# A change to a kernel

A Trainium2 kernel in raw Bass. Each change is traced through the code before it is run; then its result is given, and at the end why.

## The inputs

From the reference program:

~~~python
kernel_name = 'mk_gnn_resnorm_d1_gnn_r64_1eed80'
_drawn_inputs = setup_inputs
def setup_inputs(seed: int=0):
    np.random.seed(seed)
    _w = jnp.asarray
    def _rec_inputs():
        import jax
        import jax.numpy as jnp
        _gk = jax.random.key(seed)
        x = -0.0006008 + 1.001 * jax.random.normal(jax.random.fold_in(_gk, 1), (100000, 128), jnp.float32)
        src = jax.random.randint(jax.random.fold_in(_gk, 2), (50000,), 0, 100000, jnp.int32)
        dst = jax.random.randint(jax.random.fold_in(_gk, 3), (50000,), 0, 100000, jnp.int32)
        _o = jnp.argsort(dst, stable=True)
        src = src[_o]
        dst = dst[_o]
        edge_attr_64 = -0.000128692 + 0.999872 * jax.random.normal(jax.random.fold_in(_gk, 12), (50000, 64), jnp.float32)
        return (x, src, dst, edge_attr_64)
    x, src, dst, edge_attr_64 = _rec_inputs()
    def _L0_gnn_setup():
        import jax, jax.numpy as jnp
        import numpy as np
        N_NODES = 20000
        N_EDGES = 10000
        D_NODE = 128
        D_EDGE = 64
        D_OUT = 128
        key = jax.random.key(seed)
        ks = jax.random.split(key, 7)
        feats_node = jax.random.normal(ks[0], (N_NODES, D_NODE), dtype=jnp.float32)
        feats_edge = jax.random.normal(ks[1], (N_EDGES, D_EDGE), dtype=jnp.float32)
        Wn = 0.5 * jax.random.normal(ks[2], (D_OUT, D_NODE), dtype=jnp.float32)
        We = 0.5 * jax.random.normal(ks[3], (D_OUT, D_EDGE), dtype=jnp.float32)
        Wa = 0.5 * jax.random.normal(ks[4], (1, 3 * D_OUT), dtype=jnp.float32)
        src = jax.random.randint(ks[5], (N_EDGES,), 0, N_NODES, dtype=jnp.int32)
        dst = jax.random.randint(ks[6], (N_EDGES,), 0, N_NODES, dtype=jnp.int32)
        return {'feats_node': feats_node, 'feats_edge': feats_edge, 'Wn': Wn, 'We': We, 'Wa': Wa, 'src': src, 'dst': dst}
    _L0_gnn_all = _L0_gnn_setup()
    _L0_gnn_in = {k: v for k, v in _L0_gnn_all.items() if k in ('Wn', 'We', 'Wa')}
    del _L0_gnn_all
    return {'x': x, 'src': src, 'dst': dst, 'edge_attr_64': edge_attr_64, 'L0_gnn_Wn': _L0_gnn_in['Wn'], 'L0_gnn_We': _L0_gnn_in['We'], 'L0_gnn_Wa': _L0_gnn_in['Wa']}
def setup_inputs(seed=0):
    import zlib
    import numpy as np
    out = dict(_drawn_inputs(seed))
    spreads = {}
    factors = {}
    for name, (base, spread) in spreads.items():
        noise = np.random.default_rng([zlib.crc32(name.encode()), seed]).standard_normal(out[name].shape)
        drawn = base * np.exp(spread * noise) if base else spread * noise
        out[name] = jnp.asarray(drawn.astype(out[name].dtype))
    for name, factor in factors.items():
        out[name] = (out[name] * factor).astype(out[name].dtype)
    return out
~~~

## The kernel

This version passes the check below. Parts that the changes do not touch are left out, as marked.

~~~python
import numpy as np
import concourse.bass as bass
from concourse import mybir
from contextlib import ExitStack
fp32 = mybir.dt.float32
i32 = mybir.dt.int32
ALU = mybir.AluOpType
ACT = mybir.ActivationFunctionType
AX = mybir.AxisListType
P = 128
STEP = 16
RUN = 200
K = 32
Q = 4
QG = K // Q
RING = 3
BIG = 1e38
EPS = 1e-5
SLOPE = 0.2
def gnn_layer(nc, x, src, dst, edge, Wn, We, Wa, out):
    N, D = x.shape
    E, DE = edge.shape
    NT = -(-N // P)
    LAST = N - (NT - 1) * P
    NB = -(-NT // P)
    GF = NT // K
    TT = NT - GF * K
    TQ = -(-TT // Q)
    LOOPS = (GF - 2) // RING
    WR = (E - P) // STEP + 1
    WR16 = WR // 16 * 16
    NR = E // RUN
    assert E % RUN == 0 and E % STEP == 0 and (E - P) % STEP == 0 and D == P and TT > 0
    EP = E // P
    CH = 39
    NCH = EP // CH
    ER = E - EP * P
    assert EP % CH == 0
    windows_src = nc.dram_tensor("windows_src", (WR, P), i32, kind="Internal").ap()
    windows_dst = nc.dram_tensor("windows_dst", (WR, P), i32, kind="Internal").ap()
    windows_edge = nc.dram_tensor("windows_edge", (WR, P), fp32, kind="Internal").ap()
    edge_score = nc.dram_tensor("edge_score", (E,), fp32, kind="Internal").ap()
    tile_rows = nc.dram_tensor("tile_rows", (NB * P, 2 * P + 2), fp32, kind="Internal").ap()
    def overlapped(a, rows, first=0):
        return bass.AP(tensor=a.tensor, offset=first * STEP, ap=[[STEP, rows], [1, P]])
    ctx = ExitStack()
    with ctx:
        def sb(name, shape, dt=fp32):
            return ctx.enter_context(nc.sbuf_tensor(name, shape, dt))
        def pb(name):
            return ctx.enter_context(nc.psum_tensor(name, [P, 512], fp32))
        def sem(name):
            return ctx.enter_context(nc.semaphore(name))
# ... lines 54 to 56 left out
        node_iota = sb("node_iota", [P, P])
        first_i = sb("first_i", [P, NB], i32)
        first = sb("first", [P, NB])
# ... lines 60 to 93 left out
        we = sb("we", [P, DE])
        wa = sb("wa", [P, 3])
        wn_t = sb("wn_t", [D, P])
        v_src = sb("v_src", [P, D])
        v_dst = sb("v_dst", [D, P])
        v_edge = sb("v_edge", [P, DE])
        edge_in = sb("edge_in", [P, 2, CH, DE])
        edge_rest = sb("edge_rest", [P, DE])
        score = sb("score", [P, EP])
        score_rest = sb("score_rest", [P, 1])
        minus_half = sb("minus_half", [P, Q])
        x_ring = sb("x_ring", [P, RING, K, D])
        rows_ring = sb("rows_ring", [K, RING, 2 * P + 2])
        index_ring = sb("index_ring", [P, RING, K], i32)
        rel_ring = sb("rel_ring", [P, RING, K])
        a_cols = sb("a_cols", [P, RING, K])
        b_cols = sb("b_cols", [P, RING, K])
        ab_cols = sb("ab_cols", [P, RING, K])
        w_cols = sb("w_cols", [P, RING, K])
        x_t = sb("x_t", [D, 2, Q * P])
        select = sb("select", [P, 2, Q * P])
        gather_t = sb("gather_t", [D, 2, Q * P])
        y_ring = sb("y_ring", [P, 4, Q * D])
        junk_a = sb("junk_a", [P, 4, Q, D], mybir.dt.bfloat16)
        junk_b = sb("junk_b", [P, 4, Q, P], mybir.dt.bfloat16)
        pen = sb("pen", [K, P + 1])
        zt = sb("zt", [K, P])
        z = sb("z", [K, P])
        m_run = sb("m_run", [K, P])
        m_seg = sb("m_seg", [K, P])
        z_sub = sb("z_sub", [K, P])
        ex = sb("ex", [K, P])
        s_run = sb("s_run", [K, P])
        s_seg = sb("s_seg", [K, P])
        s_inv = sb("s_inv", [K, P])
        alpha = sb("alpha", [K, P])
        bn6 = sb("bn6", [P, 2, Q, 6])
        mean_var = sb("mean_var", [P, 2, Q, 2])
        minus_mean = sb("minus_mean", [P, 2, Q])
        var_eps = sb("var_eps", [P, 2, Q])
        rstd = sb("rstd", [P, 2, Q])
        shift = sb("shift", [P, 2, Q])
        xt_bank = pb("xt_bank")
        b_bank = [pb(f"b_bank{i}") for i in range(2)]
        g_bank = [pb(f"g_bank{i}") for i in range(2)]
        y_bank = [pb(f"y_bank{i}") for i in range(2)]
        row_bank = pb("row_bank")
        pivots_in = sem("pivots_in")
# ... lines 142 to 157 left out
        with nc.Block() as block:
            @block.sync
            def _(sp):
                sp.dma_start(pivots_i[:, :], dst.rearrange("(a b) -> b a", b=RUN)[0:1, :],
                             allow_slow_non_contiguous=True).then_inc(pivots_in, 16)
                for table, a in ((windows_dst, dst), (windows_src, src)):
                    sp.dma_start(table[0:WR16, :], overlapped(a, WR16)).then_inc(tables_out, 16)
                    sp.dma_start(table[WR16:WR, :], overlapped(a, WR - WR16, WR16)).then_inc(tables_out, 16)
                sp.wait_ge(tables_out, 64)
            @block.gpsimd
            def _(pool):
                nc.gpsimd.iota(first_i[:, :], pattern=[[P * P, NB]], base=0, channel_multiplier=P).then_inc(iotas, 1)
                nc.gpsimd.iota(node_iota_i[:, :], pattern=[[1, P]], base=0, channel_multiplier=0).then_inc(iotas, 1)
                nc.gpsimd.memset(ident[:, :], 0.0).then_inc(iotas, 1)
                nc.gpsimd.memset(minus_half[:, :], -0.5)
                pool.wait_ge(iotas, 3)
                nc.gpsimd.affine_select(out=ident[:, :], in_=ident[:, :], compare_op=ALU.not_equal, fill=1.0,
                                        base=0, pattern=[[-1, P]], channel_multiplier=1).then_inc(iotas, 1)
                pool.wait_ge(run_ready, 1)
                for b in range(NB):
                    pool.indirect_dma_start(
                        out=runs[:, b, :], out_offset=None, in_=dst.rearrange("(a b) -> a b", b=RUN),
                        in_offset=bass.IndirectOffsetOnAxis(ap=run_i[:, b:b + 1], axis=0)).then_inc(runs_in, 16)
                pool.wait_ge(start_ready, 1)
                pool.wait_ge(tables_out, 64)
                for table, win, arrived in ((windows_src, win_src, win_src_in), (windows_dst, win_dst, win_dst_in)):
                    for b in range(NB):
                        pool.indirect_dma_start(
                            out=win[:, b, :], out_offset=None, in_=table[:, :],
                            in_offset=bass.IndirectOffsetOnAxis(ap=start_k[:, b:b + 1], axis=0)).then_inc(arrived, 16)
            @block.tensor
            def _(pe):
                pe.wait_ge(consts, 1)
                nc.tensor.matmul(row_bank[:, 0:NR], ones[0:1, :], pivots[0:1, :], start=True, stop=True).then_inc(pivots_bc, 1)
                pe.wait_ge(iotas, 4)
                n = 0
                for ready, rows in ((src_f_ready, src_f), (rel_ready, rel)):
                    pe.wait_ge(ready, 1)
                    for b in range(NB):
                        if n >= 4:
                            pe.wait_ge(cols_sb, n - 3)
                        bank = (g_bank + y_bank)[n % 4]
                        nc.tensor.transpose(bank[:, 0:P], rows[:, b, :], ident[:, :]).then_inc(cols_ps, 1)
                        n += 1
                pe.wait_ge(tally_ready, 1)
                nc.tensor.matmul(row_bank[0:1, 0:2], ones[:, 0:1], tally[:, :], start=True, stop=True).then_inc(tally_ps, 1)
            @block.scalar
            def _(act):
                for n in range(2 * NB):
                    act.wait_ge(cols_ps, n + 1)
                    bank = (g_bank + y_bank)[n % 4]
                    to = src_cols[:, n, :] if n < NB else rel_cols[:, (n - NB) * P:(n - NB + 1) * P]
                    nc.scalar.activation(to, bank[:, 0:P], ACT.Copy).then_inc(cols_sb, 1)
            @block.vector
            def _(v):
                steps = [0]
                def chain(ins):
                    steps[0] += 1
                    ins.then_inc(dve, 1)
                    v.wait_ge(dve, steps[0])
                nc.vector.memset(ones[:, :], 1.0)
                v.wait_ge(pivots_in, 16)
                nc.vector.tensor_copy(pivots[:, :], pivots_i[:, :]).then_inc(consts, 1)
                v.wait_ge(iotas, 2)
                nc.vector.tensor_copy(node_iota[:, :], node_iota_i[:, :])
                chain(nc.vector.tensor_copy(first[:, :], first_i[:, :]))
                v.wait_ge(pivots_bc, 1)
                chain(nc.vector.tensor_tensor(
                    below[:, :, 0:NR], row_bank[:, 0:NR].rearrange("p (b n) -> p b n", b=1).to_broadcast([P, NB, NR]),
                    first[:, :].rearrange("p (b n) -> p b n", n=1).to_broadcast([P, NB, NR]), ALU.is_lt))
                chain(nc.vector.tensor_reduce(count[:, :], below[:, :, 0:NR], axis=AX.X, op=ALU.add))
                chain(nc.vector.tensor_scalar(run_f[:, :], count[:, :], -1.0, 0.0, ALU.add, ALU.max))
                nc.vector.tensor_copy(run_i[:, :], run_f[:, :]).then_inc(run_ready, 1)
                v.wait_ge(runs_in, 16 * NB)
                chain(nc.vector.tensor_tensor(
                    below[:, :, 0:RUN], runs[:, :, :],
                    first[:, :].rearrange("p (b n) -> p b n", n=1).to_broadcast([P, NB, RUN]), ALU.is_lt))
                chain(nc.vector.tensor_reduce(count[:, :], below[:, :, 0:RUN], axis=AX.X, op=ALU.add))
                chain(nc.vector.scalar_tensor_tensor(out=start_f[:, :], in0=run_f[:, :], scalar=float(RUN),
                                                     in1=count[:, :], op0=ALU.mult, op1=ALU.add))
                chain(nc.vector.tensor_copy(start_i[:, :], start_f[:, :]))
                shift_bits = STEP.bit_length() - 1
                chain(nc.vector.tensor_single_scalar(start_r[:, :], start_i[:, :], shift_bits, op=ALU.arith_shift_right))
                nc.vector.tensor_single_scalar(start_k[:, :], start_r[:, :], float(WR - 1), op=ALU.min).then_inc(start_ready, 1)
                v.wait_ge(win_src_in, 16 * NB)
                nc.vector.tensor_copy(src_f[:, :, :], win_src[:, :, :]).then_inc(src_f_ready, 1)
                v.wait_ge(win_dst_in, 16 * NB)
                nc.vector.tensor_tensor(
                    rel[:, :, :], win_dst[:, :, :],
                    first[:, :].rearrange("p (b n) -> p b n", n=1).to_broadcast([P, NB, P]), ALU.subtract).then_inc(rel_ready, 1)
                v.wait_ge(rel_ready, 1)
                nc.vector.memset(same[:, :, 0:P + 2], 0.0)
                chain(nc.vector.tensor_single_scalar(in_tile[:, :, :], rel[:, :, :], 0.0, op=ALU.is_ge))
                chain(nc.vector.tensor_tensor(same[:, :, 1:P], rel[:, :, 1:P], rel[:, :, 0:P - 1], ALU.is_equal))
                chain(nc.vector.tensor_tensor(desc[:, :, 1:P], rel[:, :, 1:P], rel[:, :, 0:P - 1], ALU.is_lt))
                chain(nc.vector.scalar_tensor_tensor(out=hit[:, :, :], in0=rel[:, :, :], scalar=float(P),
                                                     in1=in_tile[:, :, :], op0=ALU.is_lt, op1=ALU.mult))
                nc.vector.tensor_reduce(tally[:, 0:1], hit[:, :, :], axis=AX.XY, op=ALU.add)
                nc.vector.tensor_reduce(tally[:, 1:2], desc[:, :, 1:P], axis=AX.XY, op=ALU.add).then_inc(tally_ready, 1)
                v.wait_ge(tally_ps, 1)
                chain(nc.vector.tensor_copy(verdict[:, :], row_bank[0:1, 0:2]))
                chain(nc.vector.tensor_single_scalar(verdict[:, 1:2], verdict[:, 1:2], 0.0, op=ALU.is_equal))
                chain(nc.vector.scalar_tensor_tensor(out=regular[:, :], in0=verdict[:, 0:1], scalar=float(E),
                                                     in1=verdict[:, 1:2], op0=ALU.is_equal, op1=ALU.mult))
# ... lines 262 to 284 left out
        g_ps = sem("g_ps")
        g_sb = sem("g_sb")
        y_ps = sem("y_ps")
        stats_ready = sem("stats_ready")
        pow_done = sem("pow_done")
        rstd_ready = sem("rstd_ready")
        normed = sem("normed")
        stored = [sem(f"stored{i}") for i in range(4)]
        ab_ready = sem("ab_ready")
        ab_row = sem("ab_row")
        rowstep = sem("rowstep")
        ROWSTEPS = 8
        sub_ready = sem("sub_ready")
        ex_ready = sem("ex_ready")
        alpha_ready = sem("alpha_ready")
        alpha_col = sem("alpha_col")
        w_ready = sem("w_ready")
        bn_step = sem("bn_step")
        def at_least(eng, sem, value):
            if not isinstance(value, int) or value > 0:
                eng.wait_ge(sem, value)
        class Group:
            def __init__(self, i, slot):
                self.i, self.slot = i, slot
                self.n = i * RING + slot
                self.tail = isinstance(i, int) and self.n == GF
                self.sizes = [min(Q, TT - Q * s) for s in range(TQ)] if self.tail else [Q] * QG
                self.tiles = sum(self.sizes)
            def exists(self):
                return not isinstance(self.i, int) or self.n <= GF
            def after(self, k):
                s = self.slot + k
                return Group(self.i + s // RING, s % RING)
        def over_groups(eng, body):
            for n in range(RING):
                body(Group(0, n))
            with eng.Fori(1, LOOPS) as i:
                for slot in range(RING):
                    body(Group(i, slot))
            for n in range(LOOPS * RING, GF + 1):
                body(Group(n // RING, n % RING))
        def load_x(sp, g):
            rows = g.tiles if not g.tail else g.tiles - 1
            sp.dma_start(x_ring[:, g.slot, 0:rows, :],
                         x[bass.ds(g.n * (K * P), rows * P), :].rearrange("(k p) d -> p k d", p=P)).then_inc(x_in[g.slot], 16)
            if g.tail:
                sp.wait_ge(x_zero, 1)
                sp.dma_start(x_ring[0:LAST, g.slot, rows, :], x[N - LAST:N, :]).then_inc(x_in[g.slot], 16)
        def load_rows(sp, g):
            sp.dma_start(rows_ring[:, g.slot, :], tile_rows[bass.ds(g.n * K, K), :]).then_inc(rows_in[g.slot], 16)
        def x_count(g):
            return (g.i + 1) * 16 + (16 if g.tail else 0)
        def fast_sync(sp):
# ... lines 338 to 341 left out
            for c in range(NCH):
                if c >= 2:
                    sp.wait_ge(edge_used, c - 1)
                sp.dma_start(edge_in[:, c % 2, :, :], edge_v[:, c * CH:(c + 1) * CH, :]).then_inc(edge_arrived[c % 2], 16)
                if c == 1:
                    sp.dma_start(edge_rest[0:ER, :], edge[EP * P:E, :]).then_inc(edge_rest_in, 16)
# ... lines 348 to 356 left out
            sp.dma_start(windows_edge[WR16:WR, :], overlapped(edge_score, WR - WR16, WR16)).then_inc(table_out, 16)
            sp.wait_ge(win_edge_in, 16 * NB)
            sp.dma_start(tile_v[:, :, P + 2:2 * P + 2], win_edge[:, :, :]).then_inc(same_out, 16)
            sp.wait_ge(same_out, 32)
            load_rows(sp, Group(0, 0))
            load_rows(sp, Group(0, 1))
            def body(g):
                ahead = g.after(2)
                if ahead.exists():
                    at_least(sp, y_ps, QG * g.n)
                    at_least(sp, alpha_ready, g.n)
                    load_x(sp, ahead)
                    load_rows(sp, ahead)
                for s, tiles in enumerate(g.sizes):
                    at_least(sp, normed, QG * g.n + s + 1)
                    row = (g.n * K + s * Q) * P
                    whole = tiles - 1 if g.tail and s == TQ - 1 else tiles
                    sp.dma_start(out[bass.ds(row, whole * P), :].rearrange("(k p) d -> p k d", p=P),
                                 y_ring[:, s % 4, 0:whole * D].rearrange("p (k d) -> p k d", d=D)).then_inc(stored[s % 4], 16)
                    if whole < tiles:
                        sp.dma_start(out[N - LAST:N, :],
                                     y_ring[0:LAST, s % 4, whole * D:tiles * D]).then_inc(stored[s % 4], 16)
            over_groups(sp, body)
            uses = [0] * 4
            for n in range(GF + 1):
                for s in range(TQ if n == GF else QG):
                    uses[s % 4] += 16
            uses[(TQ - 1) % 4] += 16
            for k in range(4):
                sp.wait_ge(stored[k], uses[k])
        def fast_gpsimd(pool):
            def gather(g, s):
                if s == 0:
                    nc.gpsimd.tensor_copy(index_ring[:, g.slot, 0:g.tiles],
                                          src_cols[:, :, :].rearrange("p b q -> p (b q)")[:, bass.ds(g.n * K, g.tiles)]
                                          ).then_inc(index_ready, 1)
                    pool.wait_ge(index_ready, g.n + 1)
                for k in range(s * Q, s * Q + g.sizes[s]):
                    pool.indirect_dma_start(
                        out=src_rows[:, g.slot, k, :], out_offset=None, in_=x[:, :],
                        in_offset=bass.IndirectOffsetOnAxis(ap=index_ring[:, g.slot, k:k + 1], axis=0)
                    ).then_inc(src_in[g.slot][s], 16)
            tail = Group(GF // RING, GF % RING)
            for n in range(2):
                for s in range(QG):
                    gather(Group(0, n), s)
                if n == 0:
                    pool.wait_ge(table_out, 32)
                    for b in range(NB):
                        pool.indirect_dma_start(
                            out=win_edge[:, b, :], out_offset=None, in_=windows_edge[:, :],
                            in_offset=bass.IndirectOffsetOnAxis(ap=start_k[:, b:b + 1], axis=0)).then_inc(win_edge_in, 16)
            def body(g):
                ahead = g.after(2)
                if ahead.exists():
                    at_least(pool, g_ps, QG * g.n)
                    if ahead.tail:
                        at_least(pool, y_ps, QG * g.n)
                        nc.gpsimd.memset(x_ring[:, ahead.slot, ahead.tiles - 1, :], 0.0).then_inc(x_zero, 1)
                for s in range(max(len(g.sizes), len(ahead.sizes) if ahead.exists() else 0)):
                    if ahead.exists() and s < len(ahead.sizes):
                        gather(ahead, s)
                    if s < len(g.sizes):
                        n = QG * g.n + s
                        t = g.sizes[s]
                        pool.wait_ge(stats_ready, n + 1)
                        nc.gpsimd.tensor_tensor(rstd[:, s % 2, 0:t], var_eps[:, s % 2, 0:t],
                                                minus_half[:, 0:t], ALU.pow).then_inc(pow_done, 1)
                        pool.wait_ge(pow_done, n + 1)
                        nc.gpsimd.tensor_tensor(shift[:, s % 2, 0:t], minus_mean[:, s % 2, 0:t],
                                                rstd[:, s % 2, 0:t], ALU.mult).then_inc(rstd_ready, 1)
            over_groups(pool, body)
        def pe_transpose(pe, g, q):
            n = QG * g.n + q
            if q == 0:
                pe.wait_ge(x_in[g.slot], x_count(g))
            at_least(pe, xt_sb, n)
            for k in range(g.sizes[q]):
                last = nc.tensor.transpose(xt_bank[:, k * P:(k + 1) * P], x_ring[:, g.slot, q * Q + k, :], ident[:, :])
            last.then_inc(xt_ps, 1)
        def pe_b(pe, g, q):
            n = QG * g.n + q
# ... lines 439 to 442 left out
        def act_xt(act, g, q):
            n = QG * g.n + q
            w = g.sizes[q] * P
            act.wait_ge(xt_ps, n + 1)
            at_least(act, b_ready, n - 1)
            nc.scalar.activation(x_t[:, q % 2, 0:w], xt_bank[:, 0:w], ACT.Copy).then_inc(xt_sb, 1)
        def dve_cols(v, g, q):
            n = QG * g.n + q
            if q == 0:
                nc.vector.tensor_copy(rel_ring[:, g.slot, 0:g.tiles],
                                      rel_cols[:, bass.ds(g.n * K, g.tiles)]).then_inc(rel_copied, 1)
                v.wait_ge(rel_copied, g.n + 1)
            v.wait_ge(src_in[g.slot][q], (g.i + 1) * 64 if not g.tail else g.i * 64 + 16 * g.sizes[q])
            for k in range(q * Q, q * Q + g.sizes[q]):
                nc.vector.tensor_tensor_reduce(out=junk_a[:, q % 4, k % Q, :], in0=src_rows[:, g.slot, k, :], in1=v_src[:, :],
# ... lines 458 to 460 left out
            for k in range(q * Q, q * Q + g.sizes[q]):
                j = k - q * Q
                last = nc.vector.scalar_tensor_tensor(
                    out=junk_b[:, q % 4, k % Q, :], in0=node_iota[:, :], scalar=rel_ring[:, g.slot, k:k + 1],
                    in1=b_bank[q % 2][:, j * P:(j + 1) * P], op0=ALU.is_equal, op1=ALU.mult,
                    accum_out=b_cols[:, g.slot, k:k + 1])
            last.then_inc(cols_done, 1)
        def dve_ab(v, g):
            at_least(v, cols_done, QG * g.n + len(g.sizes))
            t = g.tiles
            nc.vector.tensor_tensor(ab_cols[:, g.slot, 0:t], a_cols[:, g.slot, 0:t], b_cols[:, g.slot, 0:t],
                                    ALU.add).then_inc(ab_ready, 1)
        def pe_ab_rows(pe, g):
            pe.wait_ge(ab_ready, g.n + 1)
            nc.tensor.transpose(row_bank[0:g.tiles, 0:P], ab_cols[:, g.slot, 0:g.tiles], ident[:, :]).then_inc(ab_row, 1)
        def dve_rows_max(v, g):
            t = g.tiles
# ... lines 478 to 482 left out
            nc.vector.tensor_tensor(zt[0:t, :], row_bank[0:t, 0:P], rows_ring[0:t, g.slot, P + 2:2 * P + 2],
                                    ALU.add).then_inc(rowstep, 1)
            v.wait_ge(rowstep, base + 1)
            nc.vector.scalar_tensor_tensor(out=z[0:t, :], in0=zt[0:t, :], scalar=SLOPE, in1=zt[0:t, :],
                                           op0=ALU.mult, op1=ALU.max).then_inc(rowstep, 1)
            v.wait_ge(rowstep, base + 2)
            nc.vector.tensor_tensor_scan(m_run[0:t, :], pen[0:t, 0:P], z[0:t, :], 0.0, ALU.add, ALU.max).then_inc(rowstep, 1)
            v.wait_ge(rowstep, base + 3)
            nc.vector.tensor_tensor_scan(m_seg[0:t, ::-1], pen[0:t, P:0:-1], m_run[0:t, ::-1], 0.0,
                                         ALU.add, ALU.max).then_inc(rowstep, 1)
            v.wait_ge(rowstep, base + 4)
            nc.vector.tensor_tensor(z_sub[0:t, :], z[0:t, :], m_seg[0:t, :], ALU.subtract).then_inc(sub_ready, 1)
        def act_exp(act, g):
            act.wait_ge(sub_ready, g.n + 1)
            nc.scalar.activation(ex[0:g.tiles, :], z_sub[0:g.tiles, :], ACT.Exp).then_inc(ex_ready, 1)
        def dve_rows_sum(v, g):
            t = g.tiles
            base = ROWSTEPS * g.n
            v.wait_ge(ex_ready, g.n + 1)
            nc.vector.tensor_tensor_scan(s_run[0:t, :], rows_ring[0:t, g.slot, 0:P], ex[0:t, :], 0.0,
                                         ALU.mult, ALU.add).then_inc(rowstep, 1)
            v.wait_ge(rowstep, base + 5)
            nc.vector.tensor_tensor_scan(s_seg[0:t, ::-1], rows_ring[0:t, g.slot, P:0:-1], s_run[0:t, ::-1], 0.0,
                                         ALU.mult, ALU.max).then_inc(rowstep, 1)
            v.wait_ge(rowstep, base + 6)
            nc.vector.scalar_tensor_tensor(out=s_run[0:t, :], in0=s_seg[0:t, :], scalar=0.0, in1=s_seg[0:t, :],
                                           op0=ALU.is_equal, op1=ALU.add).then_inc(rowstep, 1)
            v.wait_ge(rowstep, base + 7)
            nc.vector.reciprocal(s_inv[0:t, :], s_run[0:t, :]).then_inc(rowstep, 1)
            v.wait_ge(rowstep, base + 8)
            nc.vector.tensor_tensor(alpha[0:t, :], ex[0:t, :], s_inv[0:t, :], ALU.mult).then_inc(alpha_ready, 1)
        def pe_alpha_cols(pe, g):
            at_least(pe, alpha_ready, g.n + 1)
            t = g.tiles
            nc.tensor.transpose(row_bank[:, 256:256 + t], alpha[0:t, :], ident[0:t, 0:t]).then_inc(alpha_col, 1)
        def act_w(act, g):
            act.wait_ge(alpha_col, g.n + 1)
            nc.scalar.activation(w_cols[:, g.slot, 0:g.tiles], row_bank[:, 256:256 + g.tiles], ACT.Copy).then_inc(w_ready, 1)
        def dve_select(v, g, s):
            n = QG * g.n + s
            at_least(v, g_ps, n - 1)
            for k in range(g.sizes[s]):
                col = s * Q + k
                last = nc.vector.tensor_scalar(
                    select[:, s % 2, k * P:(k + 1) * P], node_iota[:, :], rel_ring[:, g.slot, col:col + 1],
                    w_cols[:, g.slot, col:col + 1], ALU.is_equal, ALU.mult)
            last.then_inc(sel_ready, 1)
        def pe_gather(pe, g, s):
            n = QG * g.n + s
            pe.wait_ge(sel_ready, n + 1)
            at_least(pe, g_sb, n - 1)
            for k in range(g.sizes[s]):
                last = nc.tensor.matmul(g_bank[s % 2][:, k * P:(k + 1) * P], src_rows[:, g.slot, s * Q + k, :],
                                        select[:, s % 2, k * P:(k + 1) * P], start=True, stop=True)
            last.then_inc(g_ps, 1)
        def act_gather(act, g, s):
            n = QG * g.n + s
            w = g.sizes[s] * P
            at_least(act, g_ps, n + 1)
            at_least(act, y_ps, n - 1)
            nc.scalar.activation(gather_t[:, s % 2, 0:w], g_bank[s % 2][:, 0:w], ACT.Copy).then_inc(g_sb, 1)
        def pe_residual(pe, g, s):
            t = g.sizes[s]
            n = QG * g.n + s
            at_least(pe, normed, n - 1)
            nc.tensor.matmul(y_bank[s % 2][:, 0:t * D], ident[:, :],
                             x_ring[:, g.slot, s * Q:s * Q + t, :].rearrange("p k d -> p (k d)"), start=True, stop=False)
        def pe_project(pe, g, s):
            n = QG * g.n + s
            at_least(pe, g_sb, n + 1)
            t = g.sizes[s]
            for k in range(t):
                last = nc.tensor.matmul(y_bank[s % 2][:, k * D:(k + 1) * D], gather_t[:, s % 2, k * P:(k + 1) * P],
                                        wn_t[:, :], start=False, stop=(k == t - 1))
            last.then_inc(y_ps, 1)
        def dve_stats(v, g, s):
            n = QG * g.n + s
            t = g.sizes[s]
            at_least(v, y_ps, n + 1)
            for k in range(t):
                last = nc.vector.bn_stats(bn6[:, s % 2, k, :], y_bank[s % 2][:, k * D:(k + 1) * D])
            last.then_inc(bn_step, 1)
            v.wait_ge(bn_step, 2 * n + 1)
            for k in range(t):
                last = nc.vector.bn_aggr(mean_var[:, s % 2, k, :], bn6[:, s % 2, k, :])
            last.then_inc(bn_step, 1)
            v.wait_ge(bn_step, 2 * n + 2)
            nc.vector.tensor_scalar(minus_mean[:, s % 2, 0:t], mean_var[:, s % 2, 0:t, 0], -1.0, None, ALU.mult)
            nc.vector.tensor_scalar(var_eps[:, s % 2, 0:t], mean_var[:, s % 2, 0:t, 1], EPS, None, ALU.add).then_inc(stats_ready, 1)
        def act_norm(act, g, s):
            n = QG * g.n + s
            act.wait_ge(rstd_ready, n + 1)
            at_least(act, stored[s % 4], 16 * (QG // 4 * g.n + s // 4))
            for k in range(g.sizes[s]):
                last = nc.scalar.activation(y_ring[:, s % 4, k * D:(k + 1) * D], y_bank[s % 2][:, k * D:(k + 1) * D],
                                            ACT.Identity, scale=rstd[:, s % 2, k:k + 1], bias=shift[:, s % 2, k:k + 1])
            last.then_inc(normed, 1)
        def fast_tensor(pe):
            pe.wait_ge(weights_in, 48)
            nc.tensor.transpose(g_bank[0][:, 0:P], wn[:, :], ident[:, :]).then_inc(weights_ps, 1)
            nc.tensor.matmul(g_bank[1][:, 0:D], wa[:, 0:1].to_broadcast([P, P]), wn[:, :], start=True, stop=True).then_inc(weights_ps, 1)
            nc.tensor.matmul(y_bank[0][:, 0:P], wn[:, :], wa[:, 1:2].to_broadcast([P, P]), start=True, stop=True).then_inc(weights_ps, 1)
            nc.tensor.matmul(y_bank[1][:, 0:DE], wa[:, 2:3].to_broadcast([P, P]), we[:, :], start=True, stop=True).then_inc(weights_ps, 1)
            pe.wait_ge(weights_sb, 4)
            zero = Group(0, 0)
            for q in range(QG):
                pe_transpose(pe, zero, q)
                pe_b(pe, zero, q)
            pe_ab_rows(pe, zero)
            pe_alpha_cols(pe, zero)
            def body(g):
                nxt = g.after(1)
                nq = len(nxt.sizes) if nxt.exists() else 0
                for s in range(len(g.sizes)):
                    pe_gather(pe, g, s)
                    if 2 * s < nq:
                        pe_transpose(pe, nxt, 2 * s)
                    pe_residual(pe, g, s)
                    if 2 * s < nq:
                        pe_b(pe, nxt, 2 * s)
                    if 2 * s + 1 < nq:
                        pe_transpose(pe, nxt, 2 * s + 1)
                    pe_project(pe, g, s)
                    if 2 * s + 1 < nq:
                        pe_b(pe, nxt, 2 * s + 1)
                    if s == 4 and nq:
                        pe_ab_rows(pe, nxt)
                    if s == 6 and nq:
                        pe_alpha_cols(pe, nxt)
            over_groups(pe, body)
        def fast_scalar(act):
            for n, (to, bank, w) in enumerate(((wn_t, g_bank[0], P), (v_src, g_bank[1], D), (v_dst, y_bank[0], P), (v_edge, y_bank[1], DE))):
                act.wait_ge(weights_ps, n + 1)
                nc.scalar.activation(to[:, :], bank[:, 0:w], ACT.Copy).then_inc(weights_sb, 1)
            zero = Group(0, 0)
            for q in range(QG):
                act_xt(act, zero, q)
            act_exp(act, zero)
            act_w(act, zero)
            def body(g):
                nxt = g.after(1)
                nq = len(nxt.sizes) if nxt.exists() else 0
                for s in range(len(g.sizes)):
                    if 2 * s < nq:
                        act_xt(act, nxt, 2 * s)
                    act_gather(act, g, s)
                    if 2 * s + 1 < nq:
                        act_xt(act, nxt, 2 * s + 1)
                    if s:
                        act_norm(act, g, s - 1)
                    if s == 5 and nq:
                        act_exp(act, nxt)
                    if s == 7 and nq:
                        act_w(act, nxt)
                act_norm(act, g, len(g.sizes) - 1)
            over_groups(act, body)
        def fast_vector(v):
            v.wait_ge(weights_sb, 4)
            for c in range(NCH):
                v.wait_ge(edge_arrived[c % 2], 16 * (c // 2 + 1))
                nc.vector.tensor_tensor(
                    edge_in[:, c % 2, :, :], edge_in[:, c % 2, :, :],
                    v_edge[:, :].rearrange("p (t d) -> p t d", t=1).to_broadcast([P, CH, DE]), ALU.mult).then_inc(edge_mul, 1)
                v.wait_ge(edge_mul, c + 1)
                nc.vector.tensor_reduce(score[:, c * CH:(c + 1) * CH], edge_in[:, c % 2, :, :], axis=AX.X,
                                        op=ALU.add).then_inc(edge_used, 1)
            v.wait_ge(edge_rest_in, 16)
            nc.vector.tensor_tensor_reduce(out=junk_a[0:ER, 3, 3, 0:DE], in0=edge_rest[0:ER, :], in1=v_edge[0:ER, :],
                                           scale=1.0, scalar=0.0, op0=ALU.mult, op1=ALU.add,
                                           accum_out=score_rest[0:ER, :]).then_inc(score_ready, 1)
            zero = Group(0, 0)
            for q in range(QG):
                dve_cols(v, zero, q)
            dve_ab(v, zero)
            dve_rows_max(v, zero)
            dve_rows_sum(v, zero)
            def body(g):
                nxt = g.after(1)
                nq = len(nxt.sizes) if nxt.exists() else 0
                v.wait_ge(w_ready, g.n + 1)
                dve_select(v, g, 0)
                for s in range(len(g.sizes)):
                    for q in (2 * s, 2 * s + 1):
                        if q < nq:
                            dve_cols(v, nxt, q)
                    if s + 1 < len(g.sizes):
                        dve_select(v, g, s + 1)
                    if nq:
                        if s == 4:
                            dve_ab(v, nxt)
                        if s == 5:
                            dve_rows_max(v, nxt)
                        if s == 6:
                            dve_rows_sum(v, nxt)
                    dve_stats(v, g, s)
            over_groups(v, body)
        with nc.Block() as block:
            @block.sync
            def _(sp):
                ok = sp.value_load(regular[0:1, 0:1], min_val=0, max_val=1)
                with sp.If(ok):
                    fast_sync(sp)
            @block.gpsimd
            def _(pool):
                ok = pool.value_load(regular[0:1, 0:1], min_val=0, max_val=1)
                with pool.If(ok):
                    fast_gpsimd(pool)
            @block.tensor
            def _(pe):
                ok = pe.value_load(regular[0:1, 0:1], min_val=0, max_val=1)
                with pe.If(ok):
                    fast_tensor(pe)
            @block.scalar
            def _(act):
                ok = act.value_load(regular[0:1, 0:1], min_val=0, max_val=1)
                with act.If(ok):
                    fast_scalar(act)
            @block.vector
            def _(v):
                ok = v.value_load(regular[0:1, 0:1], min_val=0, max_val=1)
                with v.If(ok):
                    fast_vector(v)
_INS = ["x", "src", "dst", "edge_attr_64", "L0_gnn_Wn", "L0_gnn_We", "L0_gnn_Wa"]
def kernel(**inputs):
# ... lines 707 to 712 left out
    for name in _INS:
        a = _np.ascontiguousarray(inputs[name])
        arrays[f"in_{name}"] = a
        args.append(nc.dram_tensor(f"in_{name}", a.shape, _mybir.dt.from_np(a.dtype), kind="ExternalInput").ap())
    out = nc.dram_tensor("out_0", tuple(inputs["x"].shape), _mybir.dt.float32, kind="ExternalOutput").ap()
# ... lines 718 to 721 left out
~~~

## The check

Each version is built for the chip and then run in the instruction-level simulator with its race detector on. The run must end, and the outputs must be finite and agree with the reference within bounds. A version can fail by a data race, a semaphore race, a deadlock, NaN or inf, wrong values, a read of memory that it has not written, or a refusal by the build. The simulator fills memory that was never written with NaN and refuses most reads of bytes that still belong to an earlier tile.

## Change 1, to the kernel above

~~~diff
--- before.py
+++ after.py
@@ -13,7 +13,7 @@
 K = 32
 Q = 4
 QG = K // Q
-RING = 3
+RING = 4
 BIG = 1e38
 EPS = 1e-5
 SLOPE = 0.2
@@ -97,12 +97,13 @@
         v_src = sb("v_src", [P, D])
         v_dst = sb("v_dst", [D, P])
         v_edge = sb("v_edge", [P, DE])
-        edge_in = sb("edge_in", [P, 2, CH, DE])
         edge_rest = sb("edge_rest", [P, DE])
         score = sb("score", [P, EP])
         score_rest = sb("score_rest", [P, 1])
-        minus_half = sb("minus_half", [P, Q])
+        minus_half = sb("minus_half", [P, K])
         x_ring = sb("x_ring", [P, RING, K, D])
+        edge_in = x_ring[:, 2:4, :, :].rearrange("p r k d -> p (r k d)")[:, 0:2 * CH * DE].rearrange(
+            "p (c t d) -> p c t d", c=2, d=DE)
         rows_ring = sb("rows_ring", [K, RING, 2 * P + 2])
         index_ring = sb("index_ring", [P, RING, K], i32)
         rel_ring = sb("rel_ring", [P, RING, K])
@@ -113,7 +114,6 @@
         x_t = sb("x_t", [D, 2, Q * P])
         select = sb("select", [P, 2, Q * P])
         gather_t = sb("gather_t", [D, 2, Q * P])
-        y_ring = sb("y_ring", [P, 4, Q * D])
         junk_a = sb("junk_a", [P, 4, Q, D], mybir.dt.bfloat16)
         junk_b = sb("junk_b", [P, 4, Q, P], mybir.dt.bfloat16)
         pen = sb("pen", [K, P + 1])
@@ -127,12 +127,16 @@
         s_seg = sb("s_seg", [K, P])
         s_inv = sb("s_inv", [K, P])
         alpha = sb("alpha", [K, P])
-        bn6 = sb("bn6", [P, 2, Q, 6])
-        mean_var = sb("mean_var", [P, 2, Q, 2])
-        minus_mean = sb("minus_mean", [P, 2, Q])
-        var_eps = sb("var_eps", [P, 2, Q])
-        rstd = sb("rstd", [P, 2, Q])
-        shift = sb("shift", [P, 2, Q])
+        bn6 = sb("bn6", [P, RING, K, 6])
+        mean2 = sb("mean2", [P, K])
+        mean_gap = sb("mean_gap", [P, K])
+        moment = sb("moment", [P, K])
+        gap_sq = sb("gap_sq", [P, K])
+        moment_eps = sb("moment_eps", [P, K])
+        minus_mean = sb("minus_mean", [P, RING, K])
+        var_eps = sb("var_eps", [P, RING, K])
+        rstd = sb("rstd", [P, RING, K])
+        shift = sb("shift", [P, RING, K])
         xt_bank = pb("xt_bank")
         b_bank = [pb(f"b_bank{i}") for i in range(2)]
         g_bank = [pb(f"g_bank{i}") for i in range(2)]
@@ -289,7 +293,8 @@
         pow_done = sem("pow_done")
         rstd_ready = sem("rstd_ready")
         normed = sem("normed")
-        stored = [sem(f"stored{i}") for i in range(4)]
+        y_sb = sem("y_sb")
+        stored = [sem(f"stored{i}") for i in range(RING)]
         ab_ready = sem("ab_ready")
         ab_row = sem("ab_row")
         rowstep = sem("rowstep")
@@ -299,7 +304,8 @@
         alpha_ready = sem("alpha_ready")
         alpha_col = sem("alpha_col")
         w_ready = sem("w_ready")
-        bn_step = sem("bn_step")
+        stats_done = sem("stats_done")
+        finish_step = sem("finish_step")
         def at_least(eng, sem, value):
             if not isinstance(value, int) or value > 0:
                 eng.wait_ge(sem, value)
@@ -310,11 +316,14 @@
                 self.tail = isinstance(i, int) and self.n == GF
                 self.sizes = [min(Q, TT - Q * s) for s in range(TQ)] if self.tail else [Q] * QG
                 self.tiles = sum(self.sizes)
+                self.first = isinstance(i, int) and self.n == 0
             def exists(self):
                 return not isinstance(self.i, int) or self.n <= GF
             def after(self, k):
                 s = self.slot + k
                 return Group(self.i + s // RING, s % RING)
+        TAIL = Group(GF // RING, GF % RING)
+        STORES = 16 * (QG // 2)
         def over_groups(eng, body):
             for n in range(RING):
                 body(Group(0, n))
@@ -360,30 +369,29 @@
             sp.wait_ge(same_out, 32)
             load_rows(sp, Group(0, 0))
             load_rows(sp, Group(0, 1))
+            def store(g):
+                for s in range(0, len(g.sizes), 2):
+                    tiles = sum(g.sizes[s:s + 2])
+                    sp.wait_ge(normed, QG * g.n + min(s + 2, len(g.sizes)))
+                    whole = tiles - 1 if g.tail and s + 2 >= TQ else tiles
+                    sp.dma_start(out[bass.ds(g.n * (K * P) + s * Q * P, whole * P), :].rearrange("(k p) d -> p k d", p=P),
+                                 x_ring[:, g.slot, s * Q:s * Q + whole, :]).then_inc(stored[g.slot], 16)
+                    if whole < tiles:
+                        sp.dma_start(out[N - LAST:N, :], x_ring[0:LAST, g.slot, s * Q + whole, :]).then_inc(stored[g.slot], 16)
             def body(g):
                 ahead = g.after(2)
                 if ahead.exists():
-                    at_least(sp, y_ps, QG * g.n)
+                    at_least(sp, stored[g.after(-2).slot], STORES * (g.after(-2).i + 1))
+                    load_x(sp, ahead)
                     at_least(sp, alpha_ready, g.n)
-                    load_x(sp, ahead)
                     load_rows(sp, ahead)
-                for s, tiles in enumerate(g.sizes):
-                    at_least(sp, normed, QG * g.n + s + 1)
-                    row = (g.n * K + s * Q) * P
-                    whole = tiles - 1 if g.tail and s == TQ - 1 else tiles
-                    sp.dma_start(out[bass.ds(row, whole * P), :].rearrange("(k p) d -> p k d", p=P),
-                                 y_ring[:, s % 4, 0:whole * D].rearrange("p (k d) -> p k d", d=D)).then_inc(stored[s % 4], 16)
-                    if whole < tiles:
-                        sp.dma_start(out[N - LAST:N, :],
-                                     y_ring[0:LAST, s % 4, whole * D:tiles * D]).then_inc(stored[s % 4], 16)
+                if not g.first:
+                    store(g.after(-1))
             over_groups(sp, body)
-            uses = [0] * 4
-            for n in range(GF + 1):
-                for s in range(TQ if n == GF else QG):
-                    uses[s % 4] += 16
-            uses[(TQ - 1) % 4] += 16
-            for k in range(4):
-                sp.wait_ge(stored[k], uses[k])
+            store(TAIL)
+            for slot in range(RING):
+                groups = len(range(slot, GF, RING))
+                sp.wait_ge(stored[slot], STORES * groups + (16 * (-(-TQ // 2) + 1) if slot == TAIL.slot else 0))
         def fast_gpsimd(pool):
             def gather(g, s):
                 if s == 0:
@@ -396,7 +404,6 @@
                         out=src_rows[:, g.slot, k, :], out_offset=None, in_=x[:, :],
                         in_offset=bass.IndirectOffsetOnAxis(ap=index_ring[:, g.slot, k:k + 1], axis=0)
                     ).then_inc(src_in[g.slot][s], 16)
-            tail = Group(GF // RING, GF % RING)
             for n in range(2):
                 for s in range(QG):
                     gather(Group(0, n), s)
@@ -409,23 +416,25 @@
             def body(g):
                 ahead = g.after(2)
                 if ahead.exists():
-                    at_least(pool, g_ps, QG * g.n)
+                    at_least(pool, g_ps, QG * (g.n - 1))
                     if ahead.tail:
-                        at_least(pool, y_ps, QG * g.n)
+                        pool.wait_ge(stored[ahead.slot], STORES * ahead.i)
                         nc.gpsimd.memset(x_ring[:, ahead.slot, ahead.tiles - 1, :], 0.0).then_inc(x_zero, 1)
-                for s in range(max(len(g.sizes), len(ahead.sizes) if ahead.exists() else 0)):
+                for s in range(QG):
                     if ahead.exists() and s < len(ahead.sizes):
                         gather(ahead, s)
-                    if s < len(g.sizes):
-                        n = QG * g.n + s
-                        t = g.sizes[s]
-                        pool.wait_ge(stats_ready, n + 1)
-                        nc.gpsimd.tensor_tensor(rstd[:, s % 2, 0:t], var_eps[:, s % 2, 0:t],
-                                                minus_half[:, 0:t], ALU.pow).then_inc(pow_done, 1)
-                        pool.wait_ge(pow_done, n + 1)
-                        nc.gpsimd.tensor_tensor(shift[:, s % 2, 0:t], minus_mean[:, s % 2, 0:t],
-                                                rstd[:, s % 2, 0:t], ALU.mult).then_inc(rstd_ready, 1)
+                    if s == 2 and not g.first:
+                        pool_rstd(pool, g.after(-1))
             over_groups(pool, body)
+            pool_rstd(pool, TAIL)
+        def pool_rstd(pool, g):
+            t = g.tiles
+            pool.wait_ge(stats_ready, g.n + 1)
+            nc.gpsimd.tensor_tensor(rstd[:, g.slot, 0:t], var_eps[:, g.slot, 0:t], minus_half[:, 0:t],
+                                    ALU.pow).then_inc(pow_done, 1)
+            pool.wait_ge(pow_done, g.n + 1)
+            nc.gpsimd.tensor_tensor(shift[:, g.slot, 0:t], minus_mean[:, g.slot, 0:t], rstd[:, g.slot, 0:t],
+                                    ALU.mult).then_inc(rstd_ready, 1)
         def pe_transpose(pe, g, q):
             n = QG * g.n + q
             if q == 0:
@@ -523,9 +532,9 @@
             at_least(v, g_ps, n - 1)
             for k in range(g.sizes[s]):
                 col = s * Q + k
-                last = nc.vector.tensor_scalar(
-                    select[:, s % 2, k * P:(k + 1) * P], node_iota[:, :], rel_ring[:, g.slot, col:col + 1],
-                    w_cols[:, g.slot, col:col + 1], ALU.is_equal, ALU.mult)
+                last = nc.vector.scalar_tensor_tensor(
+                    out=select[:, s % 2, k * P:(k + 1) * P], in0=node_iota[:, :], scalar=rel_ring[:, g.slot, col:col + 1],
+                    in1=w_cols[:, g.slot, col:col + 1].to_broadcast([P, P]), op0=ALU.is_equal, op1=ALU.mult)
             last.then_inc(sel_ready, 1)
         def pe_gather(pe, g, s):
             n = QG * g.n + s
@@ -544,7 +553,8 @@
         def pe_residual(pe, g, s):
             t = g.sizes[s]
             n = QG * g.n + s
-            at_least(pe, normed, n - 1)
+            at_least(pe, y_sb, n - 1)
+            at_least(pe, stats_done, n - 1)
             nc.tensor.matmul(y_bank[s % 2][:, 0:t * D], ident[:, :],
                              x_ring[:, g.slot, s * Q:s * Q + t, :].rearrange("p k d -> p (k d)"), start=True, stop=False)
         def pe_project(pe, g, s):
@@ -556,26 +566,41 @@
                                         wn_t[:, :], start=False, stop=(k == t - 1))
             last.then_inc(y_ps, 1)
         def dve_stats(v, g, s):
-            n = QG * g.n + s
+            v.wait_ge(y_ps, QG * g.n + s + 1)
+            for k in range(g.sizes[s]):
+                last = nc.vector.bn_stats(bn6[:, g.slot, s * Q + k, :], y_bank[s % 2][:, k * D:(k + 1) * D])
+            last.then_inc(stats_done, 1)
+        def act_y(act, g, s):
             t = g.sizes[s]
-            at_least(v, y_ps, n + 1)
-            for k in range(t):
-                last = nc.vector.bn_stats(bn6[:, s % 2, k, :], y_bank[s % 2][:, k * D:(k + 1) * D])
-            last.then_inc(bn_step, 1)
-            v.wait_ge(bn_step, 2 * n + 1)
-            for k in range(t):
-                last = nc.vector.bn_aggr(mean_var[:, s % 2, k, :], bn6[:, s % 2, k, :])
-            last.then_inc(bn_step, 1)
-            v.wait_ge(bn_step, 2 * n + 2)
-            nc.vector.tensor_scalar(minus_mean[:, s % 2, 0:t], mean_var[:, s % 2, 0:t, 0], -1.0, None, ALU.mult)
-            nc.vector.tensor_scalar(var_eps[:, s % 2, 0:t], mean_var[:, s % 2, 0:t, 1], EPS, None, ALU.add).then_inc(stats_ready, 1)
+            act.wait_ge(y_ps, QG * g.n + s + 1)
+            nc.scalar.activation(x_ring[:, g.slot, s * Q:s * Q + t, :].rearrange("p k d -> p (k d)"),
+                                 y_bank[s % 2][:, 0:t * D], ACT.Copy).then_inc(y_sb, 1)
+        def dve_variance(v, g, part):
+            t = g.tiles
+            even_mean, even_m2, odd_mean, odd_m2 = (bn6[:, g.slot, 0:t, c] for c in (1, 2, 4, 5))
+            base = 2 * g.n
+            if part == 0:
+                v.wait_ge(stats_done, QG * g.n + len(g.sizes))
+                nc.vector.tensor_tensor(mean2[:, 0:t], even_mean, odd_mean, ALU.add)
+                nc.vector.tensor_tensor(mean_gap[:, 0:t], even_mean, odd_mean, ALU.subtract)
+                nc.vector.tensor_tensor(moment[:, 0:t], even_m2, odd_m2, ALU.add).then_inc(finish_step, 1)
+            elif part == 1:
+                v.wait_ge(finish_step, base + 1)
+                nc.vector.scalar_tensor_tensor(out=gap_sq[:, 0:t], in0=mean_gap[:, 0:t], scalar=0.25,
+                                               in1=mean_gap[:, 0:t], op0=ALU.mult, op1=ALU.mult)
+                nc.vector.tensor_scalar(moment_eps[:, 0:t], moment[:, 0:t], 1.0 / D, EPS, ALU.mult, ALU.add)
+                nc.vector.tensor_scalar(minus_mean[:, g.slot, 0:t], mean2[:, 0:t], -0.5, None, ALU.mult).then_inc(finish_step, 1)
+            else:
+                v.wait_ge(finish_step, base + 2)
+                nc.vector.tensor_tensor(var_eps[:, g.slot, 0:t], gap_sq[:, 0:t], moment_eps[:, 0:t],
+                                        ALU.add).then_inc(stats_ready, 1)
         def act_norm(act, g, s):
-            n = QG * g.n + s
-            act.wait_ge(rstd_ready, n + 1)
-            at_least(act, stored[s % 4], 16 * (QG // 4 * g.n + s // 4))
-            for k in range(g.sizes[s]):
-                last = nc.scalar.activation(y_ring[:, s % 4, k * D:(k + 1) * D], y_bank[s % 2][:, k * D:(k + 1) * D],
-                                            ACT.Identity, scale=rstd[:, s % 2, k:k + 1], bias=shift[:, s % 2, k:k + 1])
+            if s == 0:
+                act.wait_ge(y_sb, QG * g.n + len(g.sizes))
+                act.wait_ge(rstd_ready, g.n + 1)
+            for k in range(s * Q, s * Q + g.sizes[s]):
+                last = nc.scalar.activation(x_ring[:, g.slot, k, :], x_ring[:, g.slot, k, :], ACT.Identity,
+                                            scale=rstd[:, g.slot, k:k + 1], bias=shift[:, g.slot, k:k + 1])
             last.then_inc(normed, 1)
         def fast_tensor(pe):
             pe.wait_ge(weights_in, 48)
@@ -610,6 +635,7 @@
                     if s == 6 and nq:
                         pe_alpha_cols(pe, nxt)
             over_groups(pe, body)
+        NORM_AT = {2: (0, 1), 3: (2,), 4: (3,), 5: (4,), 6: (5,), 7: (6, 7)}
         def fast_scalar(act):
             for n, (to, bank, w) in enumerate(((wn_t, g_bank[0], P), (v_src, g_bank[1], D), (v_dst, y_bank[0], P), (v_edge, y_bank[1], DE))):
                 act.wait_ge(weights_ps, n + 1)
@@ -628,13 +654,20 @@
                     act_gather(act, g, s)
                     if 2 * s + 1 < nq:
                         act_xt(act, nxt, 2 * s + 1)
-                    if s:
-                        act_norm(act, g, s - 1)
+                    act_y(act, g, s)
+                    if not g.first and s >= 2:
+                        for m in NORM_AT[s]:
+                            act_norm(act, g.after(-1), m)
                     if s == 5 and nq:
                         act_exp(act, nxt)
                     if s == 7 and nq:
                         act_w(act, nxt)
-                act_norm(act, g, len(g.sizes) - 1)
+                if g.tail:
+                    for s in range(len(g.sizes), QG):
+                        for m in NORM_AT[s]:
+                            act_norm(act, g.after(-1), m)
+                    for s in range(len(g.sizes)):
+                        act_norm(act, g, s)
             over_groups(act, body)
         def fast_vector(v):
             v.wait_ge(weights_sb, 4)
@@ -675,7 +708,11 @@
                         if s == 6:
                             dve_rows_sum(v, nxt)
                     dve_stats(v, g, s)
+                    if s < 3 and not g.first:
+                        dve_variance(v, g.after(-1), s)
             over_groups(v, body)
+            for part in range(3):
+                dve_variance(v, TAIL, part)
         with nc.Block() as block:
             @block.sync
             def _(sp):
~~~

### Trace

1. The diff, hunk by hunk.
 - `RING = 4`: x_ring, rows_ring, index_ring, rel/a/b/ab/w_cols and their per-slot semaphores.
 - `edge_in` becomes a view of `x_ring[:, 2:4]`; `minus_half` becomes [P, K]; `y_ring` goes.
 - `bn6`, `minus_mean`, `var_eps`, `rstd`, `shift` become per-slot; new `mean2`, `mean_gap`, `moment`, `gap_sq`, `moment_eps`.
 - Semaphores `y_sb`, `stats_done`, `finish_step` are new; `stored` is per slot; `bn_step` goes.
 - `Group.first`, `TAIL`, `STORES` are new.
 - sync: `store(g.after(-1))` from x_ring, in pairs of quarters; new load wait.
 - gpsimd: looser `g_ps` wait, new tail wait, one `pool_rstd` per group.
 - `dve_select`: `scalar_tensor_tensor` with a broadcast in1.
 - PE residual waits `y_sb` and `stats_done`; new `act_y`, `dve_variance`; `act_norm` works in place in x_ring; `NORM_AT` spreads the norms.

2. Sizes. N = 100000 gives NT = 782, LAST = 32, NB = 7, GF = 24, TT = 14, TQ = 4 with tail sizes [4,4,4,2]. LOOPS = 22 // 4 = 5. The prologue runs groups 0..3, the Fori runs i = 1..4 (groups 4..19), the epilogue 20..24. TAIL = Group(6, 0), slot 0. `after(-1)` from slot 0 gives i-1 and slot 3, since -1 // 4 = -1. From group 19, `after(2)` is group 21, a full group.

3. `edge_in` view. It needs 2*39*64 = 4992 floats; slots 2 and 3 hold 8192. The split gives t = 39. Does group 2's load overwrite it early? sync's body(0) loads slot 2 with no effective stored wait (value 0). Before that stands `sp.wait_ge(same_out, 32)`, behind `win_edge_in`, which follows `table_out` and so the edge scores. Those are produced by the `tensor_reduce` calls that read `edge_in`. Lines 348 to 356, which order the score's store, are left out; any wait that made `score` ready also finished those reads. Groups 0 and 1 use slots 0 and 1. Disjoint.

4. x_ring reuse. Body(n) loads group n+2 into the slot of n-2 after `stored[...] >= STORES*(i+1)`, with STORES = 64. Body(2): group 4, slot 0, after group 0, i = 0: wait 64, which is group 0's four stores issued in body(1). Body(22): slot 0 wants 64*6 = 384, groups 0, 4, ..., 20. The stores follow `normed`, which follows `act_y`, which follows `y_ps`; the PE's transposes and residual of that group precede, and the tensor-engine page says MATMULs complete in program order. Old readers are therefore finished.

5. Tail. `pool.wait_ge(stored[0], 384)` precedes the memset of tile 13; sync loads 13 tiles, waits `x_zero`, loads 32 rows. `x_count` = 7*16+16 = 128, matching 6*16+32. The stores are 8 tiles, 5 tiles and 32 rows: 48. The final wait on slot 0 is 384 + 16*(2+1) = 432. Both agree.

6. In-place chain. `act_y` writes x_ring quarter s after `y_ps >= 8n+s+1`; that project follows the residual reading the same quarter. `act_norm` waits `y_sb` for the whole group before reading. Scale and bias come from `rstd` and `shift`, covered by `rstd_ready`, with pow already waited on through `pow_done`. sync stores after `normed`. Every link has a wait.

7. Could the lag deadlock? Take body(n). ACT at s = 2 runs `act_gather`, `act_xt(5)`, `act_y(2)`, then `act_norm(n-1, 0)`, wanting `rstd_ready >= n`. Pool gives this after gathers 0..2 of n+2 and `stats_ready >= n`. DVE gives that after `dve_stats(n, 2)` and part 2, needing `y_ps(2)` and b of quarters 4 and 5. ACT has already issued what PE needs for both. At s = 5, `act_exp` needs rows_max; DVE does it before `dve_stats(5)`, with `ab_row` from PE at s = 4. Residual(s) needs y_sb and stats_done only through s-2. No cycle. sync loads n+2 before storing n-1, and ACT body(n) needs only n+1, loaded in body(n-1).

8. Last trip. ACT body(24) has s = 0..3; NORM_AT[2], [3] run there, then [4]..[7] finish group 23. Then the tail's norms wait `rstd_ready >= 25`, from `pool_rstd(TAIL)`, fed by `dve_variance(v, TAIL, part)` after the DVE groups. DVE body(24) passes s = 0, 1, 2, so group 23 gets all three parts. No trip is missing.

9. src_rows and indices. `g_ps >= 8*(n-1)` means groups through n-2 have been gathered, and slot n+2 mod 4 held n-2. In body(1) that value is 0: slot 3 is fresh. Group 2's later gathers no longer queue behind group 0's statistics. If `carve` placed a buffer still live in the second block there, this would matter; those lines are left out, so nothing is concluded. The per-slot semaphore lists such as `src_in` are likewise unseen.

10. Arithmetic. `(even_m2+odd_m2)/128 + EPS + 0.25*(gap)^2`, mean -0.5*(sum): right if `bn_stats` stores count, mean, count times variance per half. The Trainium skill does not say. That layout is consistent with six values per tile and equal halves of 64. `finish_step` 2n+1 and 2n+2 order the RAW steps.

11. `dve_select`: in0 and in1 in SBUF, same start partition, scalar [P,1]; `.to_broadcast([P, P])` on a [P,1] slice already serves `wa`. Exact 0/1 times w, as before.

12. y_bank now has two readers released together: `dve_stats` and `act_y` both wait only `y_ps`. Both are reads, so no value depends on their order, and PE's next write waits for both counters. Yet the PSUM page says ScalarE and VectorE reading one bank and quadrant at once raise `PSUM_COLLISION` on the chip. Before, `act_norm` followed the statistics through `rstd_ready`. Nothing in the printed code orders this pair. A detector of unordered accesses concerned with writes would not see it; one that models bank reads would. This stays open.

13. Space. Printed growth: x_ring 16384, rows_ring 1032, six column rings 768, bn6 2880, other per-group statistics about 2.6 KiB; removed: edge_in 19968 and y_ring 8192. The remainder depends on left-out declarations such as src_rows, so the total cannot be formed.

14. Weighing. Counts, slots, tail and lagged order all close. The riskiest new access is ACT's copy from y_bank beside DVE's `bn_stats`, a read against a read; the overwrite is closed by `at_least(pe, stats_done, n - 1)` with `y_sb`. The forecast is a pass, with a bank conflict as the likeliest way to fail, and unseen carve lines second.

Verdict before the run: it passes the check (chance of passing: 69 in 100).

### Result

The version failed with a data race.

~~~text
PsumBankConflict: PSUM bank conflict (core 0): DVE READ(y_bank0) and the earlier Activation READ(y_bank0) both use PSUM bank 5, partitions 0-31, and nothing orders them: the earlier instruction is Activation instruction #32 and engine DVE is only synchronized with Activation instructions through #31.
Prior Instruction I-4512 : ACT Activation wait:S[y_ps]>=1 out=[dt.float32@x_ring_set:[[16384, 128], [1, 512]]] in=[dt.float32@y_bank0_set:[[512, 128], [1, 512]], 0, 1, 0] func=ActivationFunctionType.Copy  update:S[y_sb]++1
Current Instruction I-6079 : DVE BNStats wait:S[y_ps]>=1 out=[dt.float32@bn6_set:[[768, 128], [1, 6]]] in=[dt.float32@y_bank0_set:[[512, 128], [1, 128]]] 
~~~

## Trying a fix

Step 12 found this: the Activation copy I-4512 from `act_y` and the BNStats I-6079 from `dve_stats` both wait only `y_ps>=1`, then read bank 5. `dve_stats` must also wait for that quarter's `y_sb`, which keeps Activation free of a new wait.

~~~diff
--- before.py
+++ after.py
@@ -568,4 +568,5 @@
         def dve_stats(v, g, s):
             v.wait_ge(y_ps, QG * g.n + s + 1)
+            v.wait_ge(y_sb, QG * g.n + s + 1)
             for k in range(g.sizes[s]):
                 last = nc.vector.bn_stats(bn6[:, g.slot, s * Q + k, :], y_bank[s % 2][:, k * D:(k + 1) * D])
~~~

Each quarter's copy now finishes before its statistics start, and the PE still waits for both before overwriting. `act_y(s)` precedes the norms, `act_exp` and `act_w` of its step, so no cycle forms: `rows_max` stands before `dve_stats(5)`, and variance part 2 follows `dve_stats(2)`. Counts grow once per quarter on each engine. What remains is a fault hidden by this early stop, in the lagged x_ring traffic or the left-out lines; a pass is likelier. Chance of passing: 83 in 100.

The patched version passed the check.

The run confirms that one added wait removes the reported conflict and that no other fault stops the check; the patched version was not run on a chip. It cures the fault: `v.wait_ge(y_sb, QG * g.n + s + 1)` puts the two reads in order. It gives up their overlap on one quarter, while the rest of the change stays. A `stats_done` wait in `act_y` would be the mirror repair, untested.

## Why change 1 failed

The deciding rule is on the PSUM page: two engines may not use one bank and quadrant at once, reads against reads included.

In the kernel before the change, ACT's bank read was in `act_norm`, behind `rstd_ready`, which needs `pow_done`, `stats_ready` and the finished `bn_stats`.

A chip would be harmed if the reads overlap: the page measured ScalarE and VectorE reads raising `PSUM_COLLISION`, mostly with wrong data.

The trace in hindsight. Step 12 reached the exact pair and the right rule, then left it open: "A detector of unordered accesses concerned with writes would not see it". That the checker might ignore two reads was assumed, and nothing in the text of the check exempts reads. Step 12's own remark that "no value depends on their order" holds only where the two reads do not overlap; on the page, colliding reads mostly return wrong data.

Step 14 then ranked a pass above an unordered pair present in every quarter of every group, and cited `at_least(pe, stats_done, n - 1)` and `y_sb`, rightly, for the overwrite. Those waits order PE's later overwrite after both reads; they do nothing between ACT and DVE. Taking the page's rule as the checker's rule would have settled it.

The counts in steps 2, 4, 5 and 13 hold on recount. With the one wait added, the patched version passed, so the pair was the only fault that the check found.

To carry over. When a change lets two engines access the same quadrant of one PSUM bank, even if both only read, find a wait, direct or through another engine, that puts one access after the other. Two waits on the same PE semaphore do not, and a later PE wait for both protects only the overwrite.
